# A change to a kernel

A Trainium2 kernel in raw Bass. Each change is traced through the code before it is run; then its result is given, and at the end why.

## The inputs

From the reference program:

~~~python
kernel_name = 'mk_metaformer_d1_conv_nchw256_0f2dba'
_drawn_inputs = setup_inputs
def setup_inputs(seed: int = 0):
    np.random.seed(seed)
    _w = jnp.asarray
    def _rec_inputs():
        import jax
        import jax.numpy as jnp
        _gk = jax.random.key(seed)
        x = -0.0009896 + 1 * jax.random.normal(jax.random.fold_in(_gk, 1), (2, 256, 56, 56), jnp.float32)
        return x
    x = _rec_inputs()
    def _L0_conv_setup():
        import jax, jax.numpy as jnp
        import numpy as np
        K = 7
        NH = 8
        def _window_start(L, k):
            i = jnp.arange(L)
            return jnp.clip(i - k // 2, 0, L - k)
        key = jax.random.key(seed)
        ks = jax.random.split(key, 5)
        B, C, H, W = (2, 256, 56, 56)
        return {'x': jax.random.normal(ks[0], (B, C, H, W), dtype=jnp.float32), 'w_qkv': jax.random.normal(ks[1], (3 * C, C), dtype=jnp.float32) * 0.02, 'b_qkv': jnp.zeros((3 * C,), dtype=jnp.float32), 'rpb': jax.random.normal(ks[2], (NH, 2 * K - 1, 2 * K - 1), dtype=jnp.float32) * 0.02, 'w_proj': jax.random.normal(ks[3], (C, C), dtype=jnp.float32) * 0.02, 'b_proj': jnp.zeros((C,), dtype=jnp.float32)}
    _L0_conv_all = _L0_conv_setup()
    _L0_conv_in = {k: v for k, v in _L0_conv_all.items() if k in ('w_qkv', 'b_qkv', 'rpb', 'w_proj', 'b_proj', )}
    del _L0_conv_all
    def _L0_ffn_setup():
        import jax, jax.numpy as jnp
        import numpy as np
        TOP_K = 2
        key = jax.random.key(seed)
        ks = jax.random.split(key, 4)
        B, L, D, H, E = (8, 4096, 256, 1024, 8)
        s = 0.02
        return {'x': jax.random.normal(ks[0], (B, L, D), jnp.float32), 'Wg': jax.random.normal(ks[1], (D, E), jnp.float32) * s, 'bg': jnp.zeros((E,), jnp.float32), 'W1': jax.random.normal(ks[2], (E, D, H), jnp.float32) * s, 'b1': jnp.zeros((E, H), jnp.float32), 'W2': jax.random.normal(ks[3], (E, H, D), jnp.float32) * s, 'b2': jnp.zeros((E, D), jnp.float32)}
    _L0_ffn_all = _L0_ffn_setup()
    _L0_ffn_in = {k: v for k, v in _L0_ffn_all.items() if k in ('Wg', 'bg', 'W1', 'b1', 'W2', 'b2', )}
    del _L0_ffn_all
    return {
        "x": x,
        "L0_conv_w_qkv": _L0_conv_in["w_qkv"],
        "L0_conv_b_qkv": _L0_conv_in["b_qkv"],
        "L0_conv_rpb": _L0_conv_in["rpb"],
        "L0_conv_w_proj": _L0_conv_in["w_proj"],
        "L0_conv_b_proj": _L0_conv_in["b_proj"],
        "L0_ffn_Wg": _L0_ffn_in["Wg"],
        "L0_ffn_bg": _L0_ffn_in["bg"],
        "L0_ffn_W1": _L0_ffn_in["W1"],
        "L0_ffn_b1": _L0_ffn_in["b1"],
        "L0_ffn_W2": _L0_ffn_in["W2"],
        "L0_ffn_b2": _L0_ffn_in["b2"],
    }
def setup_inputs(seed=0):
    import zlib
    import numpy as np
    out = dict(_drawn_inputs(seed))
    spreads = {'L0_conv_b_qkv': (0.0, 0.1),
     'L0_conv_b_proj': (0.0, 0.1),
     'L0_ffn_bg': (0.0, 0.1),
     'L0_ffn_b1': (0.0, 0.307),
     'L0_ffn_b2': (0.0, 0.1)}
    factors = {'L0_conv_w_qkv': 3.096, 'L0_conv_rpb': 28.237}
    for name, (base, spread) in spreads.items():
        noise = np.random.default_rng([zlib.crc32(name.encode()), seed]).standard_normal(out[name].shape)
        drawn = base * np.exp(spread * noise) if base else spread * noise
        out[name] = jnp.asarray(drawn.astype(out[name].dtype))
    for name, factor in factors.items():
        out[name] = (out[name] * factor).astype(out[name].dtype)
    return out
~~~

## The kernel

This version passes the check below. Parts that the changes do not touch are left out, as marked.

~~~python
import math
import concourse.bass as bass
from concourse import mybir
from contextlib import ExitStack
F32 = mybir.dt.float32
F16 = mybir.dt.float16
BF16 = mybir.dt.bfloat16
I32 = mybir.dt.int32
U32 = mybir.dt.uint32
ALU = mybir.AluOpType
ACT = mybir.ActivationFunctionType
AX = mybir.AxisListType
# ... lines 13 to 15 left out
NH, HD, WIN = 8, 32, 7
HALF = WIN // 2
QR, QC = 8, 8
TQ = QR * QC
QT = 112
HP = NH // 2
VW = 4 * HD + 2
VROW = HP * VW
KR, KCOL = QR + WIN - 1, QC + WIN - 1
KEYS = KR * KCOL
# ... lines 26 to 31 left out
KC_ROWS = KR // 2
CK = KC_ROWS * KCOL
MODC = 24
NEG = -30000.0
BIAS_R, BIAS_C = KR + HALF * 2, KCOL + HALF * 2
# ... lines 37 to 39 left out
HC = FH // 128
# ... lines 41 to 52 left out
WSCALE = 64.0
# ... lines 54 to 58 left out
def key_col(t):
    return min(max(QC * t - HALF, 0), W - KCOL)
def stage_a(nc, x, wqkv, bqk, brow, rpb, w1, ident, rpb_pad, rpb_cols, qk_hi, qk_lo, v_rows, bias, w1s):
    with ExitStack() as c:
        def sb(name, shape, dt):
            return c.enter_context(nc.sbuf_tensor(name, shape, dt))
# ... lines 65 to 68 left out
        w_hi = sb("a_w_hi", [128, KC, 3 * C], F16)
        w_lo = sb("a_w_lo", [128, KC, 3 * C], F16)
# ... lines 71 to 82 left out
        xt_hi = sb("a_xt_hi", [128, 2, KC, BAND], F16)
        xt_lo = sb("a_xt_lo", [128, 2, KC, BAND], F16)
        o_hi = sb("a_o_hi", [128, 2, 4, BAND], F16)
        o_lo = sb("a_o_lo", [128, 2, 4, BAND], F16)
        v_sb = sb("a_v", [QT, 2, TPG * HP, VW], F16)
# ... lines 88 to 103 left out
        hi_ok = sem("a_hi_ok")
# ... lines 105 to 133 left out
        with nc.Block() as block:
# ... lines 135 to 183 left out
            def _(dve):
# ... lines 185 to 199 left out
                def scale(s):
# ... lines 201 to 209 left out
                def low_half(s):
                    dve.wait_ge(hi_ok, 1)
                    dve.sem_inc(hi_ok, -1)
                    dve.tensor_tensor(xt_lo[:, s], ps_t[:, :, 0:BAND], xt_hi[:, s], ALU.subtract).then_inc(xt_ok, 1)
                def step(s, last):
# ... lines 215 to 218 left out
                    for m in range(4):
# ... lines 220 to 225 left out
                        if m == 0 and not last:
                            scale(1 - s)
# ... lines 228 to 257 left out
                scale(0)
# ... lines 259 to 273 left out
            def _(act):
# ... lines 275 to 277 left out
                def roots(s):
                    act.wait_ge(var_ok, 1)
                    act.sem_inc(var_ok, -1)
                    act.activation(sd[:, s, :], st2[:, s, :, 1], ACT.Sqrt, bias=eps[:, :]).then_inc(sd_ok, 1)
                def high_half(s):
                    act.wait_ge(t_ok, 1)
                    act.sem_inc(t_ok, -1)
                    act.copy(xt_hi[:, s], ps_t[:, :, 0:BAND]).then_inc(hi_ok, 1)
                def w1_high(s, e):
                    act.wait_ge(w1_ld[s], 16)
                    act.sem_inc(w1_ld[s], -16)
                    act.activation(w1_part(0, e, s), w1_in[:, s], ACT.Copy, scale=WSCALE)
                def w1_scaled(s):
                    act.activation(w1_in[:, s], w1_in[:, s], ACT.Copy, scale=WSCALE).then_inc(w1_hi, 1)
                def step(s, e, last):
# ... lines 293 to 296 left out
                    for m in range(4):
# ... lines 298 to 300 left out
                        else:
                            act.activation(kept(o_hi, s, m), chunk(ps_q, m), ACT.Identity,
                                           bias=b_qk[:, m:m + 1]).then_inc(qh_ok, 1)
# ... lines 304 to 322 left out
                        step(s, i + 1, False)
                step(0, E - 1, False)
                step(1, E - 1, True)
                for s in range(2):
                    act.wait_ge(stored_hi[s], 16)
                    act.wait_ge(stored_v[s], 16)
            @block.gpsimd
            def _(pool):
                def split_w1(s, e):
                    pool.wait_ge(w1_hi, 1)
                    pool.sem_inc(w1_hi, -1)
                    pool.tensor_tensor(w1_part(1, e, s), w1_in[:, s], w1_part(0, e, s), ALU.subtract).then_inc(w1_free, 1)
                pool.memset(pad[:, :, :], 0.0).then_inc(pad_step, 1)
                pool.wait_ge(pad_step, 1)
                pool.dma_start(pad[:, QR - 1:QR - 1 + RPB, QC - 1:QC - 1 + RPB], rpb).then_inc(pad_in, 16)
                pool.wait_ge(pad_in, 16)
                pool.dma_start(rpb_pad, pad[:, :, :]).then_inc(pad_in, 16)
                pool.wait_ge(pad_in, 32)
                for j in range(QC):
                    pool.dma_start(rpb_cols[j], rpb_pad[:, :, QC - 1 - j:QC - 1 - j + BIAS_C]).then_inc(pad_in, 16)
                for s in range(2):
                    split_w1(s, 0)
                pool.wait_ge(pad_in, 32 + 16 * QC)
                for i in range(QR):
                    for h in range(2):
                        pool.dma_start(bias[h * TQ + i * QC:h * TQ + (i + 1) * QC],
                                       rpb_cols[:, h * HP:(h + 1) * HP, QR - 1 - i:QR - 1 - i + BIAS_R, :]
                                       ).then_inc(pad_in, 16)
                with pool.Fori(0, GROUPS // 2) as i:
                    for s in range(2):
                        split_w1(s, i + 1)
                pool.wait_ge(pad_in, 32 + 16 * QC + 32 * QR)
            @block.tensor
            def _(pe):
                pe.wait_ge(ident_in, 16)
                parts = ((w_hi, xt_hi), (w_hi, xt_lo), (w_lo, xt_hi))
                def transposes(s):
                    pe.wait_ge(xn_ok, 1)
                    pe.sem_inc(xn_ok, -1)
                    for k in range(KC):
                        for t in range(TPG):
                            last = pe.transpose(ps_t[:, k, t * QT:(t + 1) * QT], xn[:, s, t, k * 128:(k + 1) * 128],
                                                id_a[0:QT, 0:QT])
                    last.then_inc(t_ok, 1)
                def step(s, last):
                    pe.wait_ge(xt_ok, 1)
                    pe.sem_inc(xt_ok, -1)
                    for m in range(4):
                        if m < 2:
                            pe.matmul(ps_q[:, m, 0:BAND], b_rows[:, m * 128:(m + 1) * 128], even[:, :], start=True, stop=False)
                        for n in range(3 * KC):
                            (w, xx), k = parts[n % 3], n // 3
                            mm = pe.matmul(ps_q[:, m, 0:BAND], w[:, k, m * 128:(m + 1) * 128], xx[:, s, k, :],
                                           start=n == 0 and m >= 2, stop=n == 3 * KC - 1)
                        mm.then_inc(q_ok, 1)
                    if not last:
                        transposes(1 - s)
                    pe.wait_ge(v_free, 1)
                    pe.sem_inc(v_free, -1)
                    for t in range(TPG):
                        out = ps_v[0:QT, t // 2, (t % 2) * C:(t % 2 + 1) * C]
                        pe.matmul(out, even[:, 0:QT], b_rows[:, C:2 * C], start=True, stop=False)
                        for n in range(3 * KC):
                            (w, xx), k = parts[n % 3], n // 3
                            mm = pe.matmul(out, xx[:, s, k, t * QT:(t + 1) * QT], w[:, k, 2 * C:3 * C],
                                           start=False, stop=n == 3 * KC - 1)
                        if t % 2:
                            mm.then_inc(v_ok, 1)
                transposes(0)
                pe.wait_ge(w_ok, 1)
                pe.wait_ge(even_ok, 1)
                with pe.Fori(0, GROUPS // 2 - 1):
                    for s in range(2):
                        step(s, False)
                step(0, False)
                step(1, True)
def stage_b(nc, qk_hi, qk_lo, v_rows, bias, q_mask, k_mask, ident16, attn):
    with ExitStack() as c:
        def sb(name, shape, dt):
            return c.enter_context(nc.sbuf_tensor(name, shape, dt))
# ... lines 403 to 408 stand in the diff
        q_st1 = sb("b_q1", [128, 2, HP, 2, BAND], F16)
        q_st2 = sb("b_q2", [96, 2, HP, 2, BAND], F16)
# ... lines 411 to 420 stand in the diff
        ps_p = c.enter_context(nc.psum_tensor("b_ps_p", [128, 2, 1024], F16))
        ps_o = c.enter_context(nc.psum_tensor("b_ps_o", [128, 2, 512], F32))
        ident_in = sem("b_ident_in")
        q_mask_in = sem("b_q_mask_in")
        band_in = [sem(f"b_band_in{i}") for i in range(2)]
        v_in = [sem(f"b_v_in{i}") for i in range(COLS)]
        clear = sem("b_clear")
        q_clear = sem("b_q_clear")
        s_ok = sem("b_s_ok")
        m_ok = sem("b_m_ok")
        p_ok = sem("b_p_ok")
        hi_ok = sem("b_hi_ok")
        lo_ok = sem("b_lo_ok")
        t_ok = sem("b_t_ok")
        pt_ok = sem("b_pt_ok")
        o_ok = sem("b_o_ok")
        norm = sem("b_norm")
        scaled = sem("b_scaled")
        o_free = sem("b_o_free")
        o_out = sem("b_o_out")
        v_free = sem("b_v_free")
        qk_used = sem("b_qk_used")
        stored = [sem(f"b_stored{i}") for i in range(COLS)]
        grid = attn.rearrange("(b h w) c -> b h w c", b=B, h=H)
        v_grid = v_rows.rearrange("(b h w) c -> b h w c", b=B, h=H)
        TP = 2 * COLS
# ... lines 447 to 454 stand in the diff
            return j // SPT if j is not None and j < STEPS and j % SPT == 0 else None
        with nc.Block() as block:
            @block.sync
            def _(sp):
                sp.dma_start(id_b[:, :], ident16).then_inc(ident_in, 16)
                k_rows = ((k_st1, 0, 0, qk_hi), (k_st1, 32, 0, qk_lo), (k_st1, 64, 1, qk_hi),
                          (k_st1, 96, 1, qk_lo), (k_st2, 0, 0, qk_hi), (k_st2, 32, 1, qk_hi))
                q_rows = ((q_st1, 0, 0, qk_hi), (q_st1, 32, 0, qk_hi), (q_st1, 64, 1, qk_hi),
                          (q_st1, 96, 1, qk_hi), (q_st2, 0, 0, qk_lo), (q_st2, 32, 1, qk_lo))
                def load_k(s, r0, rows):
                    for dst, row, h, src in rows:
                        sp.dma_start(dst[row:row + 32, s, :, :],
                                     src[:, 2 + h, bass.ds(s * H * W + r0 * W, KR * W)].rearrange("(h d) n -> d h n", d=HD)
                                     ).then_inc(band_in[s], 16)
                def load_q(s, r, rows):
                    for dst, row, h, src in rows:
                        sp.dma_start(dst[row:row + 32, s, :, h, :],
                                     src[:, h, bass.ds(s * H * W + r * BAND, BAND)].rearrange("(h d) n -> d h n", d=HD)
                                     ).then_inc(band_in[s], 16)
                def load_mask(s, r):
                    cls = 0 if r == 0 else (2 if r == BANDS - 1 else 1)
                    sp.dma_start(k_st2[64:96, s], k_mask[cls].rearrange("p (a n) -> p a n", a=1
                                                                       ).to_broadcast([32, HP, KR * W])
                                 ).then_inc(band_in[s], 16)
                def load_part(s, r, r0, part):
                    if part in (0, 1):
                        load_k(s, r0, k_rows[3 * part:3 * part + 3])
                    elif part in (2, 3):
                        load_q(s, r, q_rows[3 * part - 6:3 * part - 3])
                    elif isinstance(r, int):
                        load_mask(s, r)
                    else:
                        sp.sem_inc(band_in[s], 16)
                def load_v(s, t, r0):
                    for j in range(2):
                        sp.dma_start(v_st[:, t, j, :],
                                     v_grid[s, bass.ds(r0 + j * KC_ROWS, KC_ROWS), key_col(t):key_col(t) + KCOL, :]
                                     ).then_inc(v_in[t], 16)
                def pair(r, r0, r_next, r0_next):
                    for s in range(2):
                        for t in range(COLS):
                            n = s * COLS + t
                            sp.wait_ge(v_free, n + 1)
                            if s == 0:
                                load_v(1, t, r0)
                            elif r_next is not None:
                                load_v(0, t, r0_next)
                            if r_next is not None and 1 <= t <= 5:
                                if t == 1:
                                    sp.wait_ge(qk_used, s + 1)
                                load_part(s, r_next, r0_next, t - 1)
                    if r_next is not None:
                        sp.sem_inc(qk_used, -2)
                    sp.sem_inc(v_free, -TP)
                for part in (0, 1, 4):
                    load_part(0, 0, 0, part)
                sp.wait_ge(q_clear, 2)
                for part in (2, 3):
                    load_part(0, 0, 0, part)
                for s in range(2):
                    sp.dma_start(q_st2[64:96, s].rearrange("p a h n -> p (a h) n"),
                                 q_mask.rearrange("p (a n) -> p a n", a=1).to_broadcast([32, 2 * HP, BAND])
                                 ).then_inc(q_mask_in, 16)
                for t in range(COLS):
                    load_v(0, t, 0)
                for part in range(5):
                    load_part(1, 0, 0, part)
                pair(0, 0, 1, QR - HALF)
                with sp.Fori(1, BANDS - 2) as r:
                    pair(r, r * QR - HALF, r + 1, (r + 1) * QR - HALF)
                pair(BANDS - 2, (BANDS - 2) * QR - HALF, BANDS - 1, H - KR)
                pair(BANDS - 1, H - KR, None, None)
            @block.tensor
            def _(pe):
                pe.wait_ge(ident_in, 16)
                pe.wait_ge(clear, 1)
                pe.wait_ge(q_mask_in, 32)
                pe.sem_inc(o_free, 2)
                def scores(j):
                    s, t = j // SPS, j // SPT % COLS
                    if j % SPS == 0:
                        pe.wait_ge(band_in[s], 13 * 16)
                        pe.sem_inc(band_in[s], -13 * 16)
                    for u in range(2):
                        hp = 2 * (j % SPT) + u
                        for rows, q, k in ((128, q_st1, k_st1), (96, q_st2, k_st2)):
                            mm = pe.matmul(ps_s[:, j % 4, u * KEYS:(u + 1) * KEYS],
                                           q[0:rows, s, hp].rearrange("p h (q t) -> p t (h q)", t=COLS)[:, t, :],
                                           k[0:rows, s, hp, :].rearrange("p (r w) -> p r w", w=W
                                                                         )[:, :, key_col(t):key_col(t) + KCOL],
                                           start=q is q_st1, stop=q is q_st2)
                    mm.then_inc(s_ok, 1)
                    return j % SPS == SPS - 1
                def transposes(j):
                    for u in range(2):
                        for half in range(2):
# ... lines 551 to 557 stand in the diff
                    t = n % COLS
                    if j % SPT == 0:
                        pe.wait_ge(o_free, 1)
                        pe.sem_inc(o_free, -1)
                        pe.wait_ge(v_in[t], 32)
                        pe.sem_inc(v_in[t], -32)
                    for u in range(2):
                        hp = 2 * (j % SPT) + u
                        terms = [(m, half, part) for m in range(2) for half, part in ((0, 0), (0, 1), (1, 0))]
                        for i, (m, half, part) in enumerate(terms):
                            width = 2 * HD if part else PVW
                            at = hp * VW + part * PVW
                            last = pe.matmul(ps_o[:, n % 2, hp * PVW:hp * PVW + width], pt_sb[:, j % 4, 4 * u + 2 * half + m, :],
                                             v_st[:, t, m, at:at + width], start=i == 0, stop=i == len(terms) - 1)
                            if u == 0 and i == 0 and signal is not None:
                                last.then_inc(signal, 1)
                    if j % SPT == SPT - 1:
                        last.then_inc(o_ok, 1)
                def pair(first, last):
                    used = {q: 0 for q in (lo_ok, pt_ok)}
                    def take(q):
                        used[q] += 1
                        pe.wait_ge(q, used[q])
                    for k in range(STEPS + (V_LAG if last else 0)):
# ... lines 582 to 587 stand in the diff
                        if tr is not None and tr < STEPS:
                            transposes(tr)
                        if va is not None:
                            values(va, qk_used if band_done else None)
                    for q, n in used.items():
                        pe.sem_inc(q, -n)
                pair(True, False)
                with pe.Fori(1, BANDS - 1):
                    pair(False, False)
                pair(False, True)
            @block.vector
            def _(dve):
                dve.memset(q_st1[:, :, :, :, :].rearrange("p s a h n -> p (s a h n)").bitcast(F32), 0.0).then_inc(q_clear, 1)
                dve.memset(p16[:, :, :].rearrange("p a n -> p (a n)").bitcast(F32), 0.0).then_inc(clear, 1)
                def bias_and_max(j, u, off):
                    t, hp = j // SPT % COLS, 2 * (j % SPT) + u
# ... lines 604 to 613 stand in the diff
                    used = {q: 0 for q in (p_ok, o_ok, norm, scaled)}
                    def take(q):
                        used[q] += 1
                        dve.wait_ge(q, used[q])
# ... lines 618 to 624 stand in the diff
                        take(o_ok)
                        dve.reciprocal(inv[:, n % 2, :], heads(n)[:, :, 2 * HD]).then_inc(norm, 1)
                    def normalise(n):
                        dve.wait_ge(stored[n % COLS], 32)
                        dve.sem_inc(stored[n % COLS], -32)
                        take(norm)
                        for h in range(2):
                            lanes = slice(h * TQ, (h + 1) * TQ)
                            done = dve.tensor_tensor(
                                o_sb[lanes, n % COLS], heads(n)[lanes, :, h * HD:(h + 1) * HD],
                                inv[lanes, n % 2, :].rearrange("p (a b) -> p a b", b=1).to_broadcast([TQ, HP, HD]),
                                ALU.mult)
                        done.then_inc(scaled, 1)
                    def release():
                        take(scaled)
                        dve.sem_inc(o_out, 1)
                        dve.sem_inc(v_free, 1)
                        dve.sem_inc(o_free, 1)
                    for k in range(STEPS + (FREE_LAG + 1 if last else 0)):
                        if k < STEPS:
                            bias_and_max(k, 0, off)
                        if tile_of(earlier(k, FREE_LAG, first)) is not None:
                            release()
                        if k < STEPS:
                            bias_and_max(k, 1, off)
                        n, ca = tile_of(earlier(k, NORM_LAG, first)), earlier(k, CAST_LAG, first)
                        if n is not None:
                            invert(n)
                        if ca is not None and ca < STEPS:
                            cast(ca)
                        if n is not None:
                            normalise(n)
                    used[s_ok] = STEPS
                    for q, n in used.items():
                        dve.sem_inc(q, -n)
                pair(row_offset(0), True, False)
                with dve.Fori(1, BANDS - 1):
                    pair(row_offset(1), False, False)
                pair(row_offset(BANDS - 1), False, True)
                for t in range(COLS):
                    dve.wait_ge(stored[t], 32)
            @block.scalar
# ... lines 667 to 674 stand in the diff
                        act.sem_inc(o_out, -1)
                    s, t = n // COLS, n % COLS
                    act.dma_start(grid[s, bass.ds(r * QR, QR), t * QC:(t + 1) * QC, h * 128:(h + 1) * 128],
                                  o_sb[h * TQ:(h + 1) * TQ, t].rearrange("p a d -> p (a d)")
                                  ).then_inc(stored[t], 16)
                def pair(r, first, last):
                    used = 0
                    for k in range(STEPS + (STORE_LAG + 2 if last else 0)):
                        if k < STEPS:
                            for u in range(2):
                                exponential(k, u)
                        for h in range(2):
                            n = tile_of(earlier(k, STORE_LAG + h, first))
                            if n is not None:
                                store(r if k >= STORE_LAG + h else r - 1, n, h)
                        ev = earlier(k, EVAC_LAG, first)
                        if ev is not None and ev < STEPS:
                            used += 1
                            act.wait_ge(t_ok, used)
                            act.copy(pt_sb[:, ev % 4, :, :].rearrange("p m q -> p (m q)").bitcast(I32),
                                     ps_p[0:CK, ev % 2, :].bitcast(I32)).then_inc(pt_ok, 1)
                    act.sem_inc(m_ok, -2 * STEPS)
                    act.sem_inc(t_ok, -used)
                pair(0, True, False)
                with act.Fori(1, BANDS - 1) as r:
                    pair(r, False, False)
                pair(BANDS - 1, False, True)
            @block.gpsimd
            def _(pool):
                pool.memset(q_st2[:, :, :, :, :].rearrange("p s a h n -> p (s a h n)").bitcast(F32), 0.0).then_inc(q_clear, 1)
                def pair(first, last):
                    used = 0
                    for k in range(STEPS + (CAST_LAG if last else 0)):
                        j = earlier(k, CAST_LAG, first)
# ... lines 709 to 715 stand in the diff
                with pool.Fori(1, BANDS - 1):
                    pair(False, False)
                pair(False, True)
def stage_c(nc, x, attn, wproj, bproj, wg, bg, ident, w2, consts, tri, tok_no, tiles, b1, b2, ident16, x1_out, slots_dram,
            spare, carry, w2s, keep):
    with ExitStack() as c:
        def sb(name, shape, dt):
            return c.enter_context(nc.sbuf_tensor(name, shape, dt))
        def sem(name):
            return c.enter_context(nc.semaphore(name))
        id_c = sb("c_ident", [128, 128], F32)
        w_p = sb("c_w_p", [128, KC, C], F32)
        w_g = sb("c_w_g", [128, KC, E], F32)
        b_f = sb("c_b_f", [128, C], F32)
        b_part = sb("c_b_part", [128, C], BF16)
        b_rows = sb("c_b_rows", [128, C], BF16)
        even = sb("c_even", [128, 128], BF16)
        b_g = sb("c_b_g", [128, E], F32)
        eps = sb("c_eps", [128, 1], F32)
        cf = sb("c_consts", [128, C_CONSTS], F32)
        tri_sb = sb("c_tri", [128, 2, 128], BF16)
        tok_sb = sb("c_tok", [128, STEPS_C * GPS], I32)
        a_sb = sb("c_a", [128, 2, GPS, C], F32)
        x_sb = sb("c_x", [128, 2, GPS, C], F32)
        x1 = sb("c_x1", [128, 2, GPS, C], F32)
        xn = sb("c_xn", [128, 2, GPS, C], F32)
        xs = sb("c_xs", [128, XS_RING, GPS, ROW], I32)
        at = sb("c_at", [128, KC, GPS * 128], F32)
        xt = sb("c_xt", [128, KC, GPS * 128], F32)
        st6 = sb("c_st6", [128, GPS, 6], F32)
        st2 = sb("c_st2", [128, 2, GPS, 2], F32)
        sd = sb("c_sd", [128, 2, GPS], F32)
        rs = sb("c_rs", [128, 2, GPS], F32)
        shift = sb("c_shift", [128, 2, GPS], F32)
        top_i = sb("c_top_i", [128, GPS, 8], U32)
        hot = sb("c_hot", [128, 2, 2 * GPS + 1, E], BF16)
        pos = sb("c_pos", [128, 2 * GPS, E], F32)
        row_f = sb("c_row_f", [128, 2 * GPS], F32)
        slot = sb("c_slot", [128, XS_RING, 2 * GPS], I32)
        w_in = sb("c_w_in", [128, 2, WCH], F32)
        tc = sb("c_tiles", [1, T_CONSTS], F32)
        n_t = sb("c_n_t", [1, E], F32)
        cnt = sb("c_cnt", [1, E], F32)
        fill = sb("c_fill", [1, E, MAXT], F32)
        ones = sb("c_ones", [1, E], F32)
        n_end = sb("c_n_end", [1, E + 1], F32)
        first = sb("c_first", [1, E + 1], F32)
        jump = sb("c_jump", [1, E], F32)
        past = sb("c_past", [1, NT, E], F32)
        move = sb("c_move", [1, NT, E], F32)
        start = sb("c_start", [1, NT], F32)
        pad_no = sb("c_pad_no", [1, E], I32)
        expert_f = sb("c_expert_f", [1, NT], F32)
        ps_a = c.enter_context(nc.psum_tensor("c_ps_a", [128, KC, 512], F32))
        ps_p = c.enter_context(nc.psum_tensor("c_ps_p", [128, 2, 512], F32))
        ps_x = c.enter_context(nc.psum_tensor("c_ps_x", [128, KC, 512], F32))
        ps_g = c.enter_context(nc.psum_tensor("c_ps_g", [128, 512], F32))
        ps_r = c.enter_context(nc.psum_tensor("c_ps_r", [128, 512], F32))
        iota = cf[:, 0:E]
        base = cf[:, E:2 * E]
        xs16 = xs[:, :, :, :].bitcast(F16)
        xs_f = xs[:, :, :, :].bitcast(F32)
        at_expert = tc[0:1, 0:E + 1]
        tile_no = tc[0:1, E + 1:E + 1 + NT]
        full_at = tc[0:1, E + 1 + NT:E + 1 + NT + MAXT]
        w_ld = sem("c_w_ld")
        b_ld = sem("c_b_ld")
        k_in = sem("c_k_in")
        keep_in = sem("c_keep_in")
        spare_in = sem("c_spare_in")
        ready = sem("c_ready")
        a_in = [sem(f"c_a_in{i}") for i in range(2)]
        x_in = [sem(f"c_x_in{i}") for i in range(2)]
        a_tr = sem("c_a_tr")
        at_ok = sem("c_at_ok")
        p_ok = sem("c_p_ok")
        add_ok = sem("c_add_ok")
        own = sem("c_own")
        var_ok = sem("c_var_ok")
        sd_ok = sem("c_sd_ok")
# ... lines 796 to 799 left out
        hi_ok = sem("c_hi_ok")
# ... lines 801 to 824 left out
        with nc.Block() as block:
# ... lines 826 to 881 left out
            def _(pe):
# ... lines 883 to 892 left out
                def project(i):
# ... lines 894 to 901 left out
                    last.then_inc(p_ok, 1)
# ... lines 903 to 945 left out
            def _(act):
# ... lines 947 to 951 left out
                def roots(i):
                    act.wait_ge(var_ok, i + 1)
                    n = groups(i)
                    act.activation(sd[:, i % 2, 0:n], st2[:, i % 2, 0:n, 1], ACT.Sqrt, bias=eps[:, :]).then_inc(sd_ok, 1)
                def normalise(i):
# ... lines 957 to 959 left out
                    for g in range(groups(i)):
                        last = act.activation(xn[:, i % 2, g, :], x1[:, i % 2, g, :], ACT.Identity,
                                              bias=shift[:, i % 2, g:g + 1], scale=rs[:, i % 2, g:g + 1])
                    last.then_inc(xn_ok, 1)
                def high_half(i):
# ... lines 965 to 968 left out
                    act.copy(xs16[:, i % XS_RING, 0:n, 0:C], xn[:, i % 2, 0:n]).then_inc(hi_ok, 1)
# ... lines 970 to 973 left out
                def high_w2(p):
                    act.wait_ge(w2_ld[p % 2], 16 * (p // 2 + 1))
                    act.activation(w2_part(0, p), w_in[:, p % 2], ACT.Copy, scale=WSCALE).then_inc(w2_hi, 1)
# ... lines 977 to 1006 left out
            def _(dve):
# ... lines 1008 to 1025 left out
                def residual(i):
# ... lines 1027 to 1031 left out
                    dve.wait_ge(p_ok, i + 1)
# ... lines 1033 to 1080 left out
                def low_half(i):
                    r, n = i % XS_RING, groups(i)
                    dve.wait_ge(hi_ok, i + 1)
# ... lines 1084 to 1089 left out
                def tables():
# ... lines 1091 to 1100 left out
                    link(dve.scalar_tensor_tensor(first[:, :], n_end[:, :], -float(ST), at_expert, ALU.mult, ALU.add))
# ... lines 1102 to 1106 left out
                    link(dve.tensor_tensor(jump[:, :], first[:, 1:E + 1], first[:, 0:E], ALU.subtract))
# ... lines 1108 to 1142 left out
def stage_e(nc, slots_dram, out, w1s, w2s, keep):
    with ExitStack() as c:
        def sb(name, shape, dt):
            return c.enter_context(nc.sbuf_tensor(name, shape, dt))
# ... lines 1147 to 1152 left out
        xt = sb("e_xt", [128, 2, 2, 4, 128], F16)
        gf = sb("e_gf", [128, 4, ST], F32)
        g_hi = sb("e_g_hi", [128, 2, HC, ST], F16)
        g_lo = sb("e_g_lo", [128, 2, HC, ST], F16)
# ... lines 1157 to 1163 left out
        ps_x = c.enter_context(nc.psum_tensor("e_ps_x", [128, 2 * 4 * 128], F16))
        ps_h = c.enter_context(nc.psum_tensor("e_ps_h", [128, 4, 512], F32))
        ps_y = c.enter_context(nc.psum_tensor("e_ps_y", [128, 2, 512], F32))
        xg16 = xg[:, :, :, :].bitcast(F16)
# ... lines 1168 to 1174 left out
        hi_ok = sem("e_hi_ok")
# ... lines 1176 to 1185 left out
        with nc.Block() as block:
# ... lines 1187 to 1252 left out
            def _(pe):
# ... lines 1254 to 1261 left out
                def up(m, e, first):
# ... lines 1263 to 1265 left out
                    for hc in range(HC):
                        if not first or hc >= 4:
                            pe.wait_ge(gs_ok, hc - 3 + (0 if first else HC))
# ... lines 1269 to 1277 left out
                    if not first:
# ... lines 1279 to 1311 left out
            def _(act):
                with act.Fori(0, NT // 2) as i:
                    for j in range(2):
                        e = act.value_load(tile_expert[0:1, bass.ds(2 * i + j, 1)], min_val=0, max_val=E - 1)
                        for hc in range(HC):
                            act.wait_ge(h_ok, j * HC + hc + 1)
                            act.activation(gf[:, hc % 4, :], ps_h[:, hc % 4, 0:ST], ACT.Gelu,
                                           bias=b1_sb[:, bass.ds(e * HC + hc, 1)], scale=1.0 / WSCALE).then_inc(g_ok, 1)
                    act.sem_inc(h_ok, -2 * HC)
            @block.vector
            def _(dve):
# ... lines 1323 to 1333 left out
                def split(s):
                    for hc in range(HC):
                        dve.wait_ge(g_ok, hc + 1)
                        dve.tensor_copy(g_hi[:, s, hc, :], gf[:, hc % 4, :]).then_inc(hi_ok, 1)
                        dve.wait_ge(hi_ok, hc + 1)
# ... lines 1339 to 1341 left out
                    dve.sem_inc(hi_ok, -HC)
# ... lines 1343 to 1391 left out
def program(nc, t, out):
    def scratch(name, shape, dt):
        return nc.dram_tensor(name, shape, dt, kind="Internal").ap()
    qk_hi = scratch("qk_hi", [128, 4, TOKENS], F16)
    qk_lo = scratch("qk_lo", [128, 4, TOKENS], F16)
    v_rows = scratch("v_rows", [TOKENS, VROW], F16)
# ... lines 1398 to 1401 left out
    with ExitStack() as c:
        w1s = c.enter_context(nc.sbuf_tensor("w1s", [128, E, 2, EW], F16))
        with nc.sbuf_tensor("bias", [2 * TQ, HP, BIAS_R, BIAS_C], F32) as bias:
            stage_a(nc, t["x"], t["wqkv"], t["bqk"], t["brow"], t["rpb"], t["w1"], t["ident"], rpb_pad, rpb_cols,
                    qk_hi, qk_lo, v_rows, bias, w1s)
            stage_b(nc, qk_hi, qk_lo, v_rows, bias, t["q_mask"], t["k_mask"], t["ident16"], attn)
        w2s = c.enter_context(nc.sbuf_tensor("w2s", [128, E, 2, EW], F16))
        carry = c.enter_context(nc.sbuf_tensor("carry", [128, E], F32))
        keep = {n: c.enter_context(nc.sbuf_tensor(f"keep_{n}", shape, dt)) for n, shape, dt in (
            ("id", [128, 128], F16), ("b1", [128, E * HC], F32), ("b2", [128, E, C], F32),
# ... lines 1412 to 1456 left out
~~~

## The check

Each version is built for the chip and then run in the instruction-level simulator with its race detector on. The run must end, and the outputs must be finite and agree with the reference within bounds. A version can fail by a data race, a semaphore race, a deadlock, NaN or inf, wrong values, a read of memory that it has not written, or a refusal by the build. The simulator fills memory that was never written with NaN and refuses most reads of bytes that still belong to an earlier tile.

## Change 1, to the kernel above

~~~diff
--- before.py
+++ after.py
@@ -403,6 +403,7 @@
         def sem(name):
             return c.enter_context(nc.semaphore(name))
         K2 = 2 * KEYS
+        RING = 7
         LANES = 2 * TQ
         PVW = 2 * HD + 2
         id_b = sb("b_ident", [128, 128], F16)
@@ -411,10 +412,10 @@
         k_st1 = sb("b_k1", [128, 2, HP, KR * W], F16)
         k_st2 = sb("b_k2", [96, 2, HP, KR * W], F16)
         v_st = sb("b_v", [CK, COLS, 2, VROW], F16)
-        s_sb = sb("b_s", [LANES, 4, K2], F32)
-        p16 = sb("b_p16", [LANES, 4, 2 * K2 + 32], F16)
+        s_sb = sb("b_s", [LANES, RING, K2], F32)
+        p16 = sb("b_p16", [LANES, RING, 2 * K2 + 32], F16)
         pt_sb = sb("b_pt", [CK, 4, 8, LANES], F16)
-        neg_max = sb("b_neg_max", [LANES, 4, 2], F32)
+        neg_max = sb("b_neg_max", [LANES, RING, 2], F32)
         inv = sb("b_inv", [LANES, 2, HP], F32)
         o_sb = sb("b_o", [LANES, COLS, HP, HD], F32)
         ps_s = c.enter_context(nc.psum_tensor("b_ps_s", [128, 4, 512], F32))
@@ -447,8 +448,8 @@
         SPT = HP // 2
         SPS = COLS * SPT
         STEPS = TP * SPT
-        CAST_LAG, READ_LAG, T_LAG, EVAC_LAG, V_LAG = 1, 4, 4, 4, 6
-        NORM_LAG, FREE_LAG, STORE_LAG = 8, 9, 10
+        CAST_LAG, T_LAG, EVAC_LAG, V_LAG = 2, 6, 5, 8
+        NORM_LAG, FREE_LAG, STORE_LAG = 10, 11, 12
         def earlier(k, lag, first):
             return k - lag if k >= lag else (None if first else k - lag + STEPS)
         def tile_of(j):
@@ -551,7 +552,7 @@
                             for n in range(2):
                                 m = 4 * u + 2 * half + n
                                 last = pe.transpose(ps_p[:, j % 2, m * LANES:(m + 1) * LANES],
-                                                    p16[:, j % 4, half * K2 + u * KEYS + n * CK:][:, 0:128], id_b[:, :])
+                                                    p16[:, j % RING, half * K2 + u * KEYS + n * CK:][:, 0:128], id_b[:, :])
                     last.then_inc(t_ok, 1)
                 def values(j, signal=None):
                     n = j // SPT
@@ -582,6 +583,8 @@
                         tr, va = (earlier(k, lag, first) for lag in (T_LAG, V_LAG))
                         if tr is not None and tr < STEPS:
                             take(lo_ok)
+                        if first and 4 <= k < T_LAG:
+                            pe.wait_ge(m_ok, 2 * (k - 4) + 2)
                         band_done = scores(k) if k < STEPS else False
                         if va is not None:
                             take(pt_ok)
@@ -604,10 +607,10 @@
                     y, xx = off + WIN - 1, key_col(t) - t * QC + WIN - 1
                     dve.wait_ge(s_ok, j + 1)
                     dve.tensor_tensor_reduce(
-                        out=s_sb[:, j % 4, u * KEYS:(u + 1) * KEYS].rearrange("p (r w) -> p r w", w=KCOL),
+                        out=s_sb[:, j % RING, u * KEYS:(u + 1) * KEYS].rearrange("p (r w) -> p r w", w=KCOL),
                         in0=ps_s[:, j % 4, u * KEYS:(u + 1) * KEYS].rearrange("p (r w) -> p r w", w=KCOL),
                         in1=bias[:, hp, y:y + KR, xx:xx + KCOL], scale=-1.0, scalar=3.0e38, op0=ALU.add, op1=ALU.min,
-                        accum_out=neg_max[:, j % 4, u:u + 1]).then_inc(m_ok, 1)
+                        accum_out=neg_max[:, j % RING, u:u + 1]).then_inc(m_ok, 1)
                 for t in range(COLS):
                     dve.sem_inc(stored[t], 32)
                 def pair(off, first, last):
@@ -618,7 +621,7 @@
                     def cast(j):
                         used[p_ok] += 2
                         dve.wait_ge(p_ok, used[p_ok])
-                        dve.tensor_copy(p16[:, j % 4, 0:K2], s_sb[:, j % 4, :]).then_inc(hi_ok, 1)
+                        dve.tensor_copy(p16[:, j % RING, 0:K2], s_sb[:, j % RING, :]).then_inc(hi_ok, 1)
                     def heads(n):
                         return ps_o[:, n % 2, 0:HP * PVW].rearrange("p (a d) -> p a d", d=PVW)
                     def invert(n):
@@ -667,8 +670,8 @@
             def _(act):
                 def exponential(j, u):
                     act.wait_ge(m_ok, 2 * j + u + 1)
-                    p = s_sb[:, j % 4, u * KEYS:(u + 1) * KEYS]
-                    act.activation(p, p, ACT.Exp, bias=neg_max[:, j % 4, u:u + 1], scale=-1.0).then_inc(p_ok, 1)
+                    p = s_sb[:, j % RING, u * KEYS:(u + 1) * KEYS]
+                    act.activation(p, p, ACT.Exp, bias=neg_max[:, j % RING, u:u + 1], scale=-1.0).then_inc(p_ok, 1)
                 def store(r, n, h):
                     if h == 0:
                         act.wait_ge(o_out, 1)
@@ -709,7 +712,7 @@
                         if j is not None and j < STEPS:
                             used += 1
                             pool.wait_ge(hi_ok, used)
-                            pool.tensor_tensor(p16[:, j % 4, K2:2 * K2], s_sb[:, j % 4, :], p16[:, j % 4, 0:K2],
+                            pool.tensor_tensor(p16[:, j % RING, K2:2 * K2], s_sb[:, j % RING, :], p16[:, j % RING, 0:K2],
                                                ALU.subtract).then_inc(lo_ok, 1)
                     pool.sem_inc(hi_ok, -used)
                 pair(True, False)
~~~

### Trace

1. The diff, in order.
   - `RING = 7` is added.
   - `s_sb`, `p16` and `neg_max` grow from 4 slots to 7.
   - The lags become CAST 2, T 6, EVAC 5, V 8, NORM 10, FREE 11, STORE 12. `READ_LAG` goes away.
   - `transposes` reads `p16[:, j % RING, ...]`.
   - PE gains a wait on `m_ok` when `first and 4 <= k < T_LAG`.
   - `bias_and_max`, `cast`, `exponential` and the GpSimd subtract index by `% RING`.
   - Unchanged: `ps_s` `j % 4`, `ps_p` `j % 2`, `pt_sb` `j % 4`, `ps_o` `n % 2`.

2. Constants. W = 56 and QC = 8 give COLS = 7, SPT = 2, SPS = 14, TP = 14, STEPS = 28 and 7 bands. 28 divides by 7, 4 and 2, so every ring index continues across a pair. A wrapped `earlier` index names the same slot on every engine. No printed line of stage_b still uses `READ_LAG`.

3. Space, per partition. K2 = 392.
   - `s_sb` 7·392·4 = 10976, `p16` 7·816·2 = 11424, `neg_max` 56.
   - `q_st1` + `q_st2` 28672, `k_st1` + `k_st2` 25088, `v_st` 14560, `pt_sb` 8192, `o_sb` 3584, ident and `inv` 288.
   - Stage total: 102840. `bias` is 4·20·20·4 = 25600. `w1s`, with EW = 2048 from the weight shape, is 65536.
   - Sum: 193976 bytes. The Trainium skill's SBUF page gives about 208 KiB usable (212992), so about 18 KiB remain.

4. `ps_s` reuse. Does `scores(k)` overwrite a bank that `bias_and_max(k-4)` still reads?
   - At k = 4 and 5 of the first pair no `lo_ok` is taken. The new line waits `m_ok` for 2 and 4, which are both halves of steps 0 and 1.
   - At k = 6, `take(lo_ok)` covers step 0. That follows `hi_ok` from `cast(0)`, which DVE issues in its iteration 2 after `bias_and_max(2, 0)` and `bias_and_max(2, 1)`. Step 2 is the old reader of bank 6 % 4 = 2.
   - A middle trip, k = 20: `lo_ok` of 14, whose cast stands in DVE iteration 16, after step 16's reads.
   - Next pair, k = 0: tr = 22, cast in iteration 24, and bank 0 was read by step 24. At k = 4, tr = 26 is cast in iteration 0 of the new pair, after bias 0.

5. Step 4 leans on a cast's completion covering earlier DVE reads. The skill calls VectorE's queue strict FIFO and says a following op does not start until the pipe empties, but warns that this does not make written data visible. Here the hazard is a finished PSUM read, not freshly written data. `normalise` has the same form: `done.then_inc(scaled, 1)` on its second op covers the first op's `ps_o` reads before PE is released. The order holds.

6. `m_ok` now has two waiting engines. Could ACT's `act.sem_inc(m_ok, -2 * STEPS)` remove counts before PE's waits at k = 4, 5? ACT subtracts after seeing 56, which needs `bias_and_max(27, 1)`, which needs `s_ok` from `scores(27)`. PE issues that after both waits. Only DVE increments `m_ok`, in order, so the decrement is ordered behind.

7. `s_sb` and `neg_max` reuse. `bias_and_max(k)` overwrites slot k % 7, held by step k-7. Its last reader is the GpSimd subtract of k-7. DVE waits `s_ok` of k; PE issued `scores(k)` after `lo_ok` of k-6, a higher count than k-7's. At k = 7, tr = 1 has been taken. The exponential of k-7 came before that subtract through `p_ok` and `hi_ok`.

8. `p16` reuse. `cast(k)` runs in DVE iteration k+2, after `s_ok` of k+2. The old reader, `transposes(k-7)`, stands in PE iteration k-1, and the skill states that matmuls complete in program order. In the last pair's tail, `cast(27)` follows `s_ok` of step 27, while `transposes(20)` stood in PE iteration 26. The 128-column read reaches 686 + 128 = 814, inside 816, and the start memset covers all 7 slots.

9. `ps_p` and `pt_sb`. `transposes(j)` at PE iteration j+6 reuses the bank of j-2. The same iteration first takes `pt_ok` of va = j-2, which closes it. `pt_sb`: the copy of ev waits `t_ok` from PE iteration ev+6. `values(ev-4)` ran in iteration ev+4, so its reads are done.

10. Does EVAC_LAG 5 below T_LAG 6 hang? ACT iteration k waits for `transposes(k-5)`, PE iteration k+1. That needs `lo_ok` of k-5 (exponential k-5, cast in DVE iteration k-3), `scores(k+1)`, and `pt_ok` of k-7 from ACT iteration k-2. All lie behind ACT's current point, since `exponential(k, u)` is already issued. At k = 27 ACT waits on the next pair's PE k = 0, whose `band_in[0]` needs the release of tile 5 in DVE iteration 21. That is met too.

11. Counts.
   - `lo_ok` takes: 22 + 5·28 + 34 = 196 = 7·28.
   - `t_ok`: 23 + 140 + 33 = 196.
   - Casts and subtracts: 26 + 140 + 30 = 196.
   - Last PE trip: k = 35, va = 27. DVE's tail reaches 39, with tile 13 normalised at 36 and released at 37. ACT's tail reaches 41, with stores at 38 and 39.

12. Output path. `values` of tile n starts at PE 2n+8. Tile n-2 is released in DVE iteration 2n+7, between its two bias calls, and needs only `scores(2n+7)`. `invert(n)` at DVE 2n+10 needs PE 2n+9. Store half 0 at ACT 2n+12 follows the `o_out` of DVE 2n+11. `store(r if k >= STORE_LAG + h else r - 1, ...)` still picks the right band.

13. Loads. `qk_used` is signalled at k = 13 and 27 through va = 5 and 19, both present in the first pair. Band 1's reload waits for tile 12, released in the next pair's iteration 7, ahead of `scores(14)`. `v_st` for tile t+7 is needed at PE 22+2t, while tile t is released at 2t+11. No cycle forms.

14. Weighing. No arithmetic changes, only slots and lags. The riskiest access is the `scores(k)` write into `ps_s[:, k % 4]`, now two steps ahead of its `lo_ok` proof. The added `m_ok` wait closes it for k = 4, 5. After that the cast's place behind both `bias_and_max` calls closes it. The remaining doubt is whether the race check credits DVE order there. The forecast is a pass.

Verdict before the run: it passes the check (chance of passing: 90 in 100).

### Result

The version passed the check. It also gave the right result on a Trainium2 chip.

## Why change 1 passed

A near version failed with a data race:

~~~text
PsumBankConflict: PSUM bank conflict (core 0): DVE READ(b_ps_s) and the earlier PE WRITE(b_ps_s) both use PSUM bank 0, partitions 0-31, and nothing orders them: the earlier instruction is PE instruction #888 and engine DVE is only synchronized with PE instructions through #872.
Prior Instruction I-1406 :  PE Matmult out=[dt.float32@b_ps_s_set+196:[[2048, 128], [1, 196]]] in=[dt.float16@b_k2_set+797:[[6272, 96], [56, 14], [1, 14]], dt.float16@b_q2_set+898:[[7168, 96], [7, 128]]] start_tensor_calc=False stop_tensor_calc=True tile_size=(128, 128) tile_position=(0, 0)  update:S[b_s_ok]++1
[cut]
~~~

From that version to this one:

~~~diff
--- before.py
+++ after.py
@@ -584,4 +584,6 @@
                         if tr is not None and tr < STEPS:
                             take(lo_ok)
+                        if first and 4 <= k < T_LAG:
+                            pe.wait_ge(m_ok, 2 * (k - 4) + 2)
                         band_done = scores(k) if k < STEPS else False
                         if va is not None:
~~~

`ps_s` has four banks, so `scores(4)` rewrites the bank that `bias_and_max(0, u)` reads. Before change 1, T_LAG was 4, and `take(lo_ok)` at k = 4 covered step 0. With T_LAG at 6, the first pair takes no `lo_ok` until k = 6, so k = 4 and 5 need their own order. `pe.wait_ge(m_ok, 2 * (k - 4) + 2)` gives it: 2, then 4, which are both reads of steps 0 and 1.

The near version lacks only these two lines. Its message names PE #888, writing `b_ps_s_set+196`. The operand offsets 797 = 784 + 13 and 898 = 896 + 2 mean hp 1, t 2, so this is the second half of `scores(4)` in bank 0. DVE is ordered only through #872; the gap of 16 fits four steps of four matmuls. The DVE read is therefore likely one in `bias_and_max(0, u)`.

From k = 6, `lo_ok` of k-6 follows `cast(k-6)`, which DVE issues after both reads of step k-4. Later pairs take it from k = 0.

The deciding rule comes from code, message and PSUM page: accesses by two engines to one bank and quadrant must be ordered.

The trace in hindsight. Step 4 decided it, with the waits 2 and 4 and the handover at k = 6. Step 3 is false in one number: 4·20·20·4 is 6400, not 25600, so the sum is 174776 bytes and about 37 KiB remain; its conclusion that the tensors fit stands. The other recounts hold: 102840 bytes for the stage, 196 for each of the three counters, 814 inside 816, and tile 12 released at iteration 7. Step 5 leaves out the Vector page's note that an op that is not held starts earlier; strict FIFO and the `scaled` precedent carry the point. Step 2 takes COLS and the band count, and step 3 takes EW, from input shapes, since their lines are left out. The pass settles step 14's doubt about whether the race check credits DVE order. The chip run gave the right result, but one run does not prove every ordering.

To carry over. When a pipeline lag grows past the depth of a PSUM ring, check the first trips, where the lagged wait is not yet taken, and find what orders each bank's rewrite behind its last reader.
